# Recommender forward pass with history pooling, batch normalisation and Dice gates

A Trainium2 kernel in raw Bass, and a series of changes to it. Each change is traced through the code, then its result is given.

The kernel scores 2048 (item, user, history) samples in 16 batch tiles of 128, ordered by a per-sample `rank`. The Vector engine builds one-hot `places` from `rank`, and Tensor matmuls move each tile's keys into `rows_ps`; the Activation engine copies them into one half of `ranked`. Pool gathers user rows into a ring of 16 slots, the Vector engine scores them against `user_now`, the Activation engine scales them, and Tensor accumulates them in `pooled_ps`. Layer 1 runs per batch tile, batch normalisation with a sigmoid gate and layer 2 follow over column spans, a final dot product is taken per tile, and Pool scatters the results through `perm`. The engines are ordered only by explicit semaphore counts, and the eight PSUM banks are reused by several views.

## The inputs

The reference program's inputs, by name, type and shape:

~~~text
r_items: int32 [2048]
r_users: int32 [2048]
r_history_users: int32 [2048, 100]
L0_rec_item_table: float32 [12500, 128]
L0_rec_user_table: float32 [62500, 128]
L0_rec_W1: float32 [384, 1024]
L0_rec_b1: float32 [1024]
L0_rec_g1: float32 [1024]
L0_rec_be1: float32 [1024]
L0_rec_a1: float32 [1]
L0_rec_W2: float32 [1024, 512]
L0_rec_b2: float32 [512]
L0_rec_g2: float32 [512]
L0_rec_be2: float32 [512]
L0_rec_a2: float32 [1]
L0_rec_W3: float32 [512, 1]
L0_rec_b3: float32 [1]
~~~

## The kernel

This version passes the check below. Parts that the changes do not touch are left out, as marked.

~~~python
from contextlib import ExitStack
import concourse.bass as bass
from concourse import mybir
P = 128
F32 = mybir.dt.float32
I32 = mybir.dt.int32
ALU = mybir.AluOpType
ACT = mybir.ActivationFunctionType
AX_X = mybir.AxisListType.X
GROUP = 4
GROUPS = 4
RING = GROUP * GROUPS
MIN_SLOTS = 20
TOP = 8
OWN_SLOTS = 5
DICE_EPS = 0.001
BN_EPS = 1e-05
CHUNK = 256
FILLERS = 12
def recommender_kernel(nc, items, users, history, item_table, user_table, W1, b1, g1, be1, a1,
                       W2, b2, g2, be2, a2, W3, b3, out):
    B, HIST = history.shape
    N_ITEM, D = item_table.shape
    N_USER = user_table.shape[0]
    D_IN, D1 = W1.shape
    D2 = W2.shape[1]
    TILES = B // P
    KX, M1, M2 = D_IN // P, D1 // P, D2 // P
    spans = [(0, P), (P, P)] + [(b, CHUNK) for b in range(CHUNK, B, CHUNK)]
    N_SPANS = len(spans)
    NARROW = 2
    QUARTER = 4 * P
    Z_DVE = 3
    LOW, HIGH = HIST // 2, HIST - MIN_SLOTS
    BINS = HIGH - LOW + 1
    LAST, LAST_ITEM = N_USER - 1, N_ITEM - 1
    SLOTS = TILES * HIST
    COLS = SLOTS + HIST + 2 * RING
    PAIRS = SLOTS // GROUP + TILES + 1
    assert D == P and D_IN == 3 * P and B % CHUNK == 0 and TILES * P == B
    assert CHUNK == 2 * P and N_USER % 2 == 0 and BINS * TILES <= 512 and 2 * TILES * TILES <= 512
    with ExitStack() as ctx:
        def sb(name, shape, dt=F32):
            return ctx.enter_context(nc.sbuf_tensor(name, shape, dt))
        def sem(name):
            return ctx.enter_context(nc.semaphore(name))
# ... lines 47 to 51 left out
        PERSON, OUT = HIST, HIST + 1
        ROW = HIST + 3
# ... lines 54 to 59 left out
        own_places = [room.rearrange("p (s b) -> p s b", b=P)
                      for room in (wide[:, at:at + OWN_SLOTS * P], work[:, 3 * M1 * CHUNK - OWN_SLOTS * P:3 * M1 * CHUNK])]
        assert at + OWN_SLOTS * P <= 4 * B
        n_idx = TILES * HIST
        assert 2 * M1 == TILES
# ... lines 65 to 122 left out
        ranked = sb("ranked", [P, 2, ROW])
        own = sb("own", [P, 2, D])
        last_row = sb("last_row", [P, D])
        last_item = sb("last_item", [P, D])
# ... lines 127 to 134 left out
        ones = sb("ones", [P, P])
        n_par = 3 * M1 + 4 * M2
        par_rows = sb("par_rows", [n_par, P])
        par = sb("par", [P, n_par])
        alphas = sb("alphas", [P, 2])
        rest = sb("rest", [P, 2])
# ... lines 141 to 165 left out
        minus_arg = sb("minus_arg", [P, TILES])
        y_sum = sb("y_sum", [P, TILES])
        root_dry = sb("root_dry", [P, 1])
        y_col = sb("y_col", [P, TILES])
        b1c, g1c, be1c = (par[:, i * M1:(i + 1) * M1] for i in range(3))
        b2c, g2c, be2c, w3c = (par[:, 3 * M1 + i * M2:3 * M1 + (i + 1) * M2] for i in range(4))
        ps = ctx.enter_context(nc.psum_tensor("ps", [P, 8, 512], F32))
        most_ps = ps[0:1, 0, 0:2 * P].rearrange("p (i b) -> p i b", b=P)
        bins_ps = ps[:, 2, 0:BINS]
        before_ps = ps[:, 2, 64:64 + BINS]
        ids_neg = ps[:, 1, 0:2 * TILES]
        ids_slot = ps[:, 1, 32:32 + 2 * TILES]
        ids_in = ps[:, 1, 64:64 + 2 * TILES]
        lasts = ps[:, 1, 96:96 + TILES]
        lasts_cut = ps[:, 1, 112:112 + TILES]
        rank = ps[:, 0, 2 * P:2 * P + TILES]
        rank_bins = ps[:, 1, 144:144 + TILES]
        same = ps[:, 1, 256:512].rearrange("p (t u) -> p t u", u=TILES)
        own_slots = [ps[:, 3, i * TILES * TILES:(i + 1) * TILES * TILES].rearrange("p (s t) -> p s t", t=TILES) for i in range(2)]
        hist_sign = [ps[:, 4 + 2 * i:6 + 2 * i, :].rearrange("p a f -> p (a f)")[:, 0:n_idx // 2] for i in range(2)]
        in_bin = ps[:, 4, 0:BINS * TILES].rearrange("p (c t) -> p c t", t=TILES)
        rows_ps = ps[:, 6, 0:ROW]
        own_ps = ps[:, 7, 0:2 * D]
        filler_ps = ps[:, 7, 3 * P:4 * P]
        par_ps = ps[:, 2, 256:256 + n_par]
        pooled_ps = ps[:, 1, 0:P]
        l1_ps = ps[:, 2:4, :].rearrange("p a (m b) -> p (a m) b", b=P)
        user_now = ps[:, 4, 0:D]
        turn_ps = ps[:, 5, 0:2 * P]
        l2_ps = [ps[:, 2 * i:2 * i + 2, :].rearrange("p a (m b) -> p (a m) b", b=CHUNK) for i in range(2)]
        avg_ps = [ps[:, 4 + 3 * i, 0:CHUNK] for i in range(2)]
        inv_ps = [ps[:, 5, i * CHUNK:(i + 1) * CHUNK] for i in range(2)]
        var_ps = ps[:, 6, 0:2]
        turned_ps = [ps[:, i, :] for i in range(4)]
        weighted_ps = [ps[:, 4 + i, :] for i in range(4)]
        ids_loaded = sem("ids_loaded")
        hist_loaded = [sem(f"hist_loaded{i}") for i in range(2)]
        par_loaded = sem("par_loaded")
        alphas_loaded = sem("alphas_loaded")
        last_loaded = sem("last_loaded")
# ... lines 206 to 214 left out
        own_moved = [sem(f"own_moved{i}") for i in range(2)]
        own_landed = [sem(f"own_landed{i}") for i in range(2)]
        own_ranked = sem("own_ranked")
        signs_made = sem("signs_made")
# ... lines 219 to 229 left out
        plan_ready = sem("plan_ready")
        par_turned = sem("par_turned")
        par_ready = sem("par_ready")
        own_placed = [sem(f"own_placed{i}") for i in range(2)]
        rows_placed = sem("rows_placed")
        tile_kept = sem("tile_kept")
        slot_no_made = sem("slot_no_made")
        turned = sem("turned")
        both_kept = sem("both_kept")
        top_found = sem("top_found")
        keys_cut = sem("keys_cut")
        sorted_out = sem("sorted_out")
        idx_ready = sem("idx_ready")
        landed = [sem(f"landed{j}") for j in range(RING)]
        arrived = sem("arrived")
        stream_over = sem("stream_over")
        user_set = sem("user_set")
        item_set = sem("item_set")
        user_kept = sem("user_kept")
        last_dotted = sem("last_dotted")
        last_weighed = sem("last_weighed")
        last_ready = sem("last_ready")
        multiplied = sem("multiplied")
        dotted = sem("dotted")
        scored = sem("scored")
        slot_scaled = sem("slot_scaled")
        rows_free = sem("rows_free")
        end_scaled = sem("end_scaled")
        slot_summed = sem("slot_summed")
        pooled = sem("pooled")
        pooled_kept = sem("pooled_kept")
# ... lines 261 to 304 left out
        N_CONSTS = 15
        N_FIRST, N_IDENT = 3, 5
        def hold(eng, semaphore, value):
            if not isinstance(value, int):
                eng.wait_ge(semaphore, value)
                eng.sem_inc(passed, 1)
            elif value > 0:
                eng.wait_ge(semaphore, value)
        def end_of(eng, t):
            return eng.value_load(ends[0:1, t + 1:t + 2], min_val=MIN_SLOTS * (t + 1), max_val=HIST * (t + 1))
        def more_of(eng, i):
            return eng.value_load(more[0:1, i:i + 1], min_val=1, max_val=TILES - OWN_SLOTS)
        def pipelined(step):
            for i in range(N_SPANS + 5):
                step(i, lambda lag, i=i: 0 <= i - lag < N_SPANS)
        def chunk(c):
            return slice(spans[c][0], spans[c][0] + spans[c][1])
        def tiles_of(c):
            return range(spans[c][0] // P, (spans[c][0] + spans[c][1]) // P)
        def dev_of(c):
            return dev[c % 3][:, 0:M1 * spans[c][1]]
        def by_block(flat, m):
            return flat.rearrange("p (m b) -> p m b", m=m)
        def stats_of(c):
            return () if c == 0 else (0, slice(0, CHUNK)) if c == 1 else (c - 1, chunk(c))
        def by_other(c):
            return range(3, M1) if c == 0 else range(M1 - 2, M1)
        def others(c):
            return sum(len(by_other(x)) for x in range(1, c + 1))
# ... lines 334 to 355 left out
        def _(pool):
            nc.gpsimd.iota(col_no[:, :], [[1, P]], base=1, channel_multiplier=0,
                           allow_small_or_imprecise_dtypes=True).then_inc(consts_made, 1)
            nc.gpsimd.memset(goes_on[:, :], 1.0).then_inc(consts_made, 1)
            pool.wait_ge(consts_made, 2)
            nc.gpsimd.memset(goes_on.rearrange("p (i t) -> p i t", t=TILES)[:, :, 0:1], 0.0).then_inc(consts_made, 1)
            nc.gpsimd.memset(ident[:, :], 0.0).then_inc(consts_made, 1)
            pool.wait_ge(consts_made, N_IDENT - 1)
            nc.gpsimd.affine_select(out=ident[:, :], in_=ident[:, :], compare_op=ALU.not_equal, fill=1.0,
                                    base=0, pattern=[[-1, P]], channel_multiplier=1).then_inc(consts_made, 1)
# ... lines 366 to 374 left out
            nc.gpsimd.iota(people[:, :, PERSON], [[1, TILES]], base=0, channel_multiplier=TILES,
                           allow_small_or_imprecise_dtypes=True).then_inc(consts_made, 1)
            pool.wait_ge(consts_made, N_CONSTS - 2)
            nc.gpsimd.affine_select(out=not_before[:, :], in_=not_before[:, :], compare_op=ALU.is_ge, fill=0.0,
                                    base=0, pattern=[[-1, P]], channel_multiplier=1).then_inc(consts_made, 1)
# ... lines 380 to 383 left out
            def gather_own(i, of, idx):
                nc.gpsimd.indirect_dma_start(of, None, (user_table, item_table)[i],
                                             bass.IndirectOffsetOnAxis(idx, 0)).then_inc(own_landed[i], 16)
            for i in range(2):
                pool.wait_ge(own_found, i + 1)
                for s in range(OWN_SLOTS):
                    gather_own(i, own_rows[i][:, s, :], own_idx[:, s + i * TILES:s + i * TILES + 1])
                    if i == 0 and s == 0:
                        nc.gpsimd.iota(slot_no, [[1, COLS]], base=0, channel_multiplier=0,
                                       allow_small_or_imprecise_dtypes=True).then_inc(slot_no_made, 1)
            pool.wait_ge(most_ready, 1)
            for i in range(2):
                with pool.Fori(0, more_of(pool, i)) as s:
                    hold(pool, own_moved[i], s + 1)
                    nc.gpsimd.tensor_copy(next_idx[:, i:i + 1], own_idx[:, bass.ds(s + (i * TILES + OWN_SLOTS), 1)]).then_inc(next_found[i], 1)
                    hold(pool, next_found[i], s + 1)
                    gather_own(i, next_row[:, i, :], next_idx[:, i:i + 1])
            def gather(q, j):
                s = q * GROUP + j
                nc.gpsimd.indirect_dma_start(rows[:, s, :], None, user_table,
                                             bass.IndirectOffsetOnAxis(slot_idx[:, s:s + 1], 0)).then_inc(landed[s], 16)
            def relay(q, count):
                for j in range(GROUP):
                    pool.wait_ge(landed[q * GROUP + j], count)
                    pool.sem_inc(arrived if j == GROUP - 1 else passed, 1)
            for q in range(GROUPS):
                pool.wait_ge(idx_ready, q + 1)
                for j in range(GROUP):
                    gather(q, j)
                    if q and j == GROUP - 2:
                        relay(q - 1, 16)
            pool.wait_ge(plan_ready, 1)
            rings = (end_of(pool, TILES - 1) >> 4) + 1
            assert RING == 16
            with pool.Fori(1, rings) as r:
                for q in range(GROUPS):
                    hold(pool, idx_ready, GROUPS * r + (q + 1))
                    hold(pool, rows_free, GROUPS * r + (q - GROUPS + 1))
                    for j in range(GROUP):
                        gather(q, j)
                        if j == GROUP - 2:
                            if q:
                                relay(q - 1, 16 * r + 16)
                            else:
                                relay(GROUPS - 1, 16 * r)
            relay(GROUPS - 1, 16 * rings)
            pool.sem_inc(stream_over, 1)
            pool.wait_ge(bn_ready[0], 1)
            def normalise(c):
                for k in by_other(c):
                    nc.gpsimd.tensor_scalar(h1[:, k, chunk(c)], h1[:, k, chunk(c)], scale1[:, k:k + 1],
                                            shift1[:, k:k + 1], ALU.mult, ALU.add).then_inc(normed_other, 1)
            def step(i, live):
                if live(2) and i - 2 >= NARROW:
                    c = i - 2
                    pool.wait_ge(gated, c + 1)
                    nc.gpsimd.tensor_scalar(dev_of(c), dev_of(c), rest[:, 0:1], alphas[:, 0:1],
                                            ALU.mult, ALU.add).then_inc(mixed, 1)
                if live(-1):
                    normalise(i + 1)
            pipelined(step)
            pool.wait_ge(perm_kept, TILES)
            for t in range(TILES):
                pool.wait_ge(y_kept, t + 1)
                nc.gpsimd.indirect_dma_start(out, bass.IndirectOffsetOnAxis(perm[:, t:t + 1], 0),
                                             y_col[:, t:t + 1], None).then_inc(stored, 16)
            pool.wait_ge(stored, 16 * TILES)
        @block.vector
        def _(dve):
# ... lines 453 to 471 left out
            def find_own(i, c, n, at):
                square = [P, TILES, TILES]
                nc.vector.tensor_tensor(own_slots[i], ids_slot[:, c].unsqueeze(1).to_broadcast(square),
                                        col_no[:, 0:TILES].unsqueeze(2).to_broadcast(square), ALU.is_equal).then_inc(prep, 1)
                dve.wait_ge(prep, at + 1)
                by_slot = slot_part.rearrange("p (s t) -> p s t", t=TILES)
                nc.vector.tensor_tensor(by_slot, own_slots[i], ids_fix[:, c].unsqueeze(1).to_broadcast(square), ALU.mult).then_inc(prep, 1)
                dve.wait_ge(prep, at + 2)
                nc.vector.tensor_reduce(own_sum[:, c], by_slot, AX_X, ALU.add).then_inc(prep, 1)
                dve.wait_ge(prep, at + 3)
                nc.vector.tensor_copy(own_idx[:, c], own_sum[:, c]).then_inc(own_found, 1)
# ... lines 483 to 487 left out
            dve.wait_ge(prep, 17)
            nc.vector.tensor_scalar(more[:, :], most_f[:, :], -float(OWN_SLOTS), 1.0, ALU.add, ALU.max).then_inc(most_ready, 1)
            for i, c, n in both:
                nc.vector.tensor_scalar(people[:, :, OUT + i], ids_far[:, c], float(n - 1), None, ALU.is_ge).then_inc(flags_set, 1)
# ... lines 492 to 526 left out
            dve.wait_ge(prep, 29)
            nc.vector.tensor_tensor(rank, rank_bins, rank_row[:, :], ALU.add).then_inc(prep, 1)
            dve.wait_ge(prep, 30)
            def find_places(t, j):
                shape = [P, M1, P]
                nc.vector.scalar_tensor_tensor(places[:, :, j, :],
                                               rank.rearrange("p (m j) -> p m j", j=2)[:, :, j].unsqueeze(2).to_broadcast(shape),
                                               -float(t * P), col_no[:, 0:P].unsqueeze(1).to_broadcast(shape),
                                               ALU.add, ALU.is_equal).then_inc(places_found, 1)
            def find_own_places(i, t):
                shape = [P, OWN_SLOTS, P]
                nc.vector.scalar_tensor_tensor(own_places[i], own_rank[:, i, 0:OWN_SLOTS].unsqueeze(2).to_broadcast(shape),
                                               -float(t * P), col_no[:, 0:P].unsqueeze(1).to_broadcast(shape),
                                               ALU.add, ALU.is_equal).then_inc(own_places_found[i], 1)
                with dve.Fori(0, own_more[i]) as s:
                    hold(dve, more_used[i], own_more[i] * t + s + 1)
                    nc.vector.scalar_tensor_tensor(more_places[i][:, :], own_rank[:, i, bass.ds(s + OWN_SLOTS, 1)].to_broadcast([P, P]),
                                                   -float(t * P), col_no[:, 0:P],
                                                   ALU.add, ALU.is_equal).then_inc(more_found[i], 1)
# ... lines 546 to 557 left out
            def find_top(t, before):
                hold(dve, keys_cut, before)
                nc.vector.max(top[:, :], ranked[:, t % 2, 0:HIST]).then_inc(top_found, 1)
            def hand_top(col, before):
                hold(dve, top_found, before + 1)
                nc.vector.tensor_scalar(stream[:, bass.ds(col, TOP)], top[:, :], -1.0, float(LAST), ALU.mult, ALU.add).then_inc(sorted_out, 1)
            def cut_top(t, before):
                hold(dve, sorted_out, before + 1)
                of = ranked[:, t % 2, 0:HIST]
                nc.vector.match_replace(of, top[:, :], of, 0.0).then_inc(keys_cut, 1)
# ... lines 568 to 596 left out
            def slots_of(t):
                return dve.value_load(tile_slots[0:1, t:t + 1], min_val=MIN_SLOTS, max_val=HIST)
            def rounds_of(slots):
                return (slots + (TOP - 1)) >> 3
# ... lines 601 to 606 left out
            dve.wait_ge(par_turned, 1)
            nc.vector.tensor_copy(par[:, :], par_ps).then_inc(par_ready, 1)
            dve.wait_ge(alphas_loaded, 48)
            nc.vector.tensor_scalar(rest[:, :], alphas[:, :], -1.0, 1.0, ALU.mult, ALU.add).then_inc(par_ready, 1)
# ... lines 611 to 620 left out
            def layer1_stats(t):
                dve.wait_ge(l1_kept, M1 * (t + 1))
                for m in range(M1):
                    nc.vector.bn_stats(stats1[:, m, t, :], h1[:, m, t * P:(t + 1) * P]).then_inc(stats_done, 1)
            def weigh(g, t, op, bound, feed=False, round_no=None):
                hold(dve, arrived, g + 1)
                at = bass.ds((g & (GROUPS - 1)) * GROUP, GROUP)
                pair = bass.ds(g * GROUP + t * GROUP, GROUP)
                nc.vector.tensor_tensor(prod[:, :, :], rows[:, at, :], user_now.unsqueeze(1).to_broadcast([P, GROUP, D]),
                                        ALU.mult).then_inc(multiplied, 1)
                if round_no is not None:
# ... lines 632 to 641 left out
                    cut_top(t + 1, sorted_before[t] + round_no)
                if feed:
                    nc.vector.tensor_copy(slot_idx[:, at], stream[:, bass.ds(g * GROUP + RING, GROUP)]).then_inc(idx_ready, 1)
            next_slots = slots_of(1)
            sorted_before = [first_rounds]
            for t in range(TILES):
                last = t + 1 == TILES
                if t:
                    begin.append(dve.snap(begin[t] + next_slots))
                if t and not last:
                    next_slots = slots_of(t + 1)
                g0, g1 = begin[t] >> 2 if t else 0, begin[t + 1] >> 2
                assert GROUP == 4
                if t:
                    hold(dve, scored, g0 + t)
                dve.wait_ge(tile_kept, t + 1)
                for placed in own_placed:
                    dve.wait_ge(placed, t + 1)
                nc.vector.scalar_tensor_tensor(user_now, last_row[:, :], ranked[:, t % 2, OUT:OUT + 1], own_ps[:, 0:D],
                                               ALU.mult, ALU.add).then_inc(user_set, 1)
                dve.wait_ge(user_set, t + 1)
                nc.vector.tensor_tensor_reduce(last_prod[:, :], last_row[:, :], user_now, 1.0, 0.0,
                                               ALU.mult, ALU.add, last_score[:, :]).then_inc(last_dotted, 1)
                if t:
                    dve.wait_ge(turned, t)
                nc.vector.scalar_tensor_tensor(own[:, 0, :], last_row[:, :], ranked[:, t % 2, OUT:OUT + 1], own_ps[:, 0:D],
                                               ALU.mult, ALU.add).then_inc(user_kept, 1)
                nc.vector.scalar_tensor_tensor(own[:, 1, :], last_item[:, :], ranked[:, t % 2, OUT + 1:OUT + 2], own_ps[:, D:2 * D],
                                               ALU.mult, ALU.add).then_inc(item_set, 1)
                dve.wait_ge(last_dotted, t + 1)
                if t:
# ... lines 673 to 680 left out
                def group(r):
                    if isinstance(r, int) and not t:
                        return r
                    return (dve.snap(r + g0) if t else r).with_bounds(max_val=HIST * (t + 1) // GROUP - 1)
                from_begin = ends_f[:, t:t + 1]
                if last:
                    with dve.Fori(0, g1 - g0) as r:
                        weigh(group(r), t, ALU.is_ge, from_begin, True)
                else:
                    rounds = rounds_of(next_slots)
                    sorted_before.append(sorted_before[t] + rounds)
# ... lines 692 to 739 left out
            def step(i, live):
                if live(3):
                    c = i - 3
                    if c < NARROW:
# ... lines 744 to 746 left out
                        dve.wait_ge(mixed_first, c + 1)
                    else:
                        dve.wait_ge(mixed, c - NARROW + 1)
                    nc.vector.tensor_tensor(h1[:, :, chunk(c)], by_block(dev_of(c), M1), h1[:, :, chunk(c)],
# ... lines 751 to 841 left out
            def finish(t):
                dve.wait_ge(y_summed, t + 1)
                nc.vector.tensor_scalar(y_col[:, t:t + 1], y_sum[:, t:t + 1], rest2[:, 0:1], bias3[:, 0:1],
                                        ALU.mult, ALU.add).then_inc(y_kept, 1)
# ... lines 846 to 854 left out
        def _(act):
# ... lines 856 to 859 left out
                nc.scalar.activation(hist_sign[i], hist_raw[:, half], ACT.Sign, scale=2.0,
                                     bias=ones[:, 0:1]).then_inc(signs_made, 1)
            for i, half in enumerate(halves):
                act.wait_ge(hist_fixed, i + 1)
                nc.scalar.activation(hist_low[:, half], hist_fix[:, half], ACT.Relu, scale=-1.0,
                                     bias=half_no[:, 0:1]).then_inc(keys_low, 1)
            for i, half in enumerate(halves):
                act.wait_ge(keys_low, i + 1)
                nc.scalar.activation(people[:, i * M1:(i + 1) * M1, 0:HIST],
                                     hist_low[:, half].rearrange("p (t h) -> p t h", h=HIST), ACT.Relu, scale=-1.0,
                                     bias=last_no[:, 0:1]).then_inc(keys_fixed, 1)
            def keep_rows(t):
                act.wait_ge(rows_placed, t + 1)
                nc.scalar.activation(perm[:, t:t + 1], rows_ps[:, PERSON:PERSON + 1], ACT.Copy).then_inc(perm_kept, 1)
                if t >= 2:
                    act.wait_ge(user_kept, t - 1)
                    act.wait_ge(item_set, t - 1)
                nc.scalar.activation(ranked[:, t % 2, :], rows_ps, ACT.Copy).then_inc(tile_kept, 1)
            keep_rows(0)
            act.wait_ge(most_ready, 1)
            for i in range(2):
                act.sem_inc(own_moved[i], 1)
                with act.Fori(0, more_of(act, i)) as s:
                    hold(act, own_landed[i], s * 16 + (OWN_SLOTS + 1) * 16)
                    nc.scalar.activation(own_rows[i][:, bass.ds(s + OWN_SLOTS, 1), :], next_row[:, i, :], ACT.Copy).then_inc(own_moved[i], 1)
            keep_rows(1)
            act.wait_ge(last_loaded, 32)
            act.wait_ge(par_ready, 2)
            act.wait_ge(slot_no_made, 3)
            for k in range(M2):
                nc.scalar.activation(w3_diag[:, k, :], ident[:, :], ACT.Copy, scale=w3c[:, k:k + 1]).then_inc(w3_spread, 1)
            act.wait_ge(plan_ready, 1)
            begin = [0]
            def keep_layer1(t, first):
                act.wait_ge(l1_done, 2 * t + first // 4 + 1)
                if t == TILES - 1:
                    act.wait_ge(stats_done, M1 * t + first + 4)
                for m in range(first, first + 4):
                    nc.scalar.activation(h1[:, m, t * P:(t + 1) * P], l1_ps[:, m, :], ACT.Identity,
                                         bias=b1c[:, m:m + 1]).then_inc(l1_kept, 1)
            def scale_rows(g, t, after):
                hold(act, scored, g + (t + 1))
                for j in range(GROUP):
                    hold(act, slot_summed, g * GROUP + (t * GROUP + j - GROUP + 1 + GROUP))
                    nc.scalar.activation(scaled[:, j, :], rows[:, bass.ds((g & (GROUPS - 1)) * GROUP + j, 1), :], ACT.Copy,
                                         scale=score[:, bass.ds(g * GROUP + (t * GROUP + j), 1)]).then_inc(
                                             slot_scaled if j < GROUP - 1 else after, 1)
            for t in range(TILES):
                begin.append(end_of(act, t))
                g0, g1 = begin[t] >> 2 if t else 0, begin[t + 1] >> 2
                act.wait_ge(last_weighed, t + 1)
                if t:
                    act.wait_ge(pooled, t)
                nc.scalar.activation(last_scaled[:, :], last_row[:, :], ACT.Copy,
                                     scale=last_weight[:, 0:1]).then_inc(last_ready, 1)
                for i in range(3):
                    scale_rows(g0 + i, t, rows_free)
                    if i == 0:
                        act.wait_ge(turned, t + 1)
                        nc.scalar.activation(both_T[:, :], turn_ps, ACT.Copy).then_inc(both_kept, 1)
                    elif t:
                        keep_layer1(t - 1, 4 * i - 4)
                with act.Fori(g0 + 3, g1) as g:
                    scale_rows(g, t, rows_free)
                if t + 2 < TILES:
                    keep_rows(t + 2)
                scale_rows(g1, t, end_scaled)
                act.wait_ge(pooled, t + 1)
                nc.scalar.activation(pooled_T[:, :], pooled_ps, ACT.Copy).then_inc(pooled_kept, 1)
            nc.scalar.activation(root_dry[:, :], ones[:, 0:1], ACT.Sqrt)
            keep_layer1(TILES - 1, 0)
# ... lines 931 to 934 left out
            def normalise(c):
                for k in range(M1):
                    if k not in by_other(c):
                        nc.scalar.activation(h1[:, k, chunk(c)], h1[:, k, chunk(c)], ACT.Identity,
                                             bias=shift1[:, k:k + 1], scale=scale1[:, k:k + 1]).then_inc(normed_act, 1)
            normalise(0)
            def step(i, live):
                if live(2):
                    c = i - 2
                    n = len(tiles_of(c))
                    act.wait_ge(var_ready, c + 1)
                    if c >= 2:
                        act.wait_ge(inverted, c - 1)
                    nc.scalar.activation(root[c % 2][:, 0:n], var_ps[:, 0:n], ACT.Sqrt, bias=var_eps[:, 0:1]).then_inc(rooted, 1)
                if live(1):
                    c = i - 1
                    if c:
                        act.wait_ge(sq_summed, c)
                    else:
                        act.wait_ge(stream_over, 1)
                    act.wait_ge(dev_ready, c + 1)
                    nc.scalar.activation(dev_sq[:, 0:M1 * spans[c][1]], dev_of(c), ACT.Square).then_inc(squared, 1)
                if live(-1) and i == 0:
                    normalise(1)
                if live(2):
                    c = i - 2
                    act.wait_ge(arg_ready, c + 1)
                    nc.scalar.activation(dev_of(c), dev_of(c), ACT.Sigmoid).then_inc(gated, 1)
                if live(-1) and i:
                    normalise(i + 1)
                if live(4):
                    c = i - 4
                    w = spans[c][1]
                    for k in range(M2):
                        act.wait_ge(l2_done, 2 * c + k // 2 + 1)
# ... lines 970 to 989 left out
        def _(pe):
# ... lines 991 to 1000 left out
            for _ in range(FILLERS):
                nc.tensor.matmul(filler_ps, ident[:, :], not_before[:, :], start=True, stop=True)
            def place_keys(t, j):
                pe.wait_ge(places_found, 2 * t + 1 + j)
                if j == 0 and t:
                    pe.wait_ge(tile_kept, t)
                    pe.wait_ge(perm_kept, t)
                for m in range(M1):
                    mm = nc.tensor.matmul(rows_ps, places[:, m, j, :], people[:, 2 * m + j, :],
                                          start=(j == 0 and m == 0), stop=(j == 1 and m == M1 - 1), skip_group_check=True)
                if j == 1:
                    mm.then_inc(rows_placed, 1)
            def place_own(i, t):
                pe.wait_ge(own_places_found[i], t + 1)
                if t == 0:
                    hold(pe, own_moved[i], own_more[i] + 1)
                elif i == 0:
                    pe.wait_ge(user_kept, t)
                    pe.wait_ge(item_set, t)
                of = own_ps[:, i * D:(i + 1) * D]
                def first(s):
                    return nc.tensor.matmul(of, own_places[i][:, s, :], own_rows[i][:, s, :], start=(i == 0 and s == 0),
                                            stop=(i == 1 and s == OWN_SLOTS - 1), skip_group_check=True)
                first(0)
                with pe.Fori(0, own_more[i]) as s:
                    hold(pe, more_found[i], own_more[i] * t + s + 1)
                    nc.tensor.matmul(of, more_places[i][:, :], own_rows[i][:, bass.ds(s + OWN_SLOTS, 1), :], start=False, stop=False,
                                     skip_group_check=True).then_inc(more_used[i], 1)
                for s in range(1, OWN_SLOTS):
                    mm = first(s)
                mm.then_inc(own_placed[i], 1)
            for used in more_used:
                pe.sem_inc(used, 1)
            pe.wait_ge(keys_fixed, 2)
            pe.wait_ge(flags_set, 2)
# ... lines 1036 to 1039 left out
            pe.wait_ge(par_loaded, 16 * 7)
            nc.tensor.transpose(par_ps, par_rows[:, :], ident[0:n_par, 0:n_par]).then_inc(par_turned, 1)
            place_keys(1, 0)
            place_keys(1, 1)
# ... lines 1044 to 1046 left out
            begin = [0]
            pe.sem_inc(slot_summed, GROUP)
            def layer1_own(t, blocks):
                if blocks.start == 0:
                    pe.wait_ge(both_kept, t + 1)
                if t:
                    pe.wait_ge(l1_kept, M1 * (t - 1) + blocks.stop)
                for m in blocks:
                    for k, of in ((0, P), (2, 0)):
                        nc.tensor.matmul(l1_ps[:, m, :], w1[:, k, m * P:(m + 1) * P], both_T[:, of:of + P],
                                         start=(k == 0 and m == blocks.start), stop=False, skip_group_check=True)
            def layer1_pooled(t):
                pe.wait_ge(pooled_kept, t + 1)
                for m in range(M1):
                    mm = nc.tensor.matmul(l1_ps[:, m, :], w1[:, 1, m * P:(m + 1) * P], pooled_T[:, :],
                                          start=False, stop=True, skip_group_check=True)
                    if m % 4 == 3:
                        mm.then_inc(l1_done, 1)
            def add_rows(g, t, end):
                for j in range(GROUP):
                    if j < GROUP - 1:
                        hold(pe, slot_scaled, g * (GROUP - 1) + (t * (GROUP - 1) + j + 1))
                    elif end:
                        pe.wait_ge(end_scaled, t + 1)
                    else:
                        hold(pe, rows_free, g + 1)
                    nc.tensor.matmul(pooled_ps, scaled[:, j, :], ident[:, :], start=False, stop=False,
                                     skip_group_check=True).then_inc(slot_summed, 1)
            for t in range(TILES):
                begin.append(end_of(pe, t))
                g0, g1 = begin[t] >> 2 if t else 0, begin[t + 1] >> 2
                pe.wait_ge(last_ready, t + 1)
                if t:
# ... lines 1080 to 1082 left out
                add_rows(g0, t, False)
                pe.wait_ge(user_kept, t + 1)
                pe.wait_ge(item_set, t + 1)
                if t:
                    pe.wait_ge(both_kept, t)
                nc.tensor.transpose(turn_ps[:, 0:P], own[:, 0, :], ident[:, :])
                nc.tensor.transpose(turn_ps[:, P:2 * P], own[:, 1, :], ident[:, :]).then_inc(turned, 1)
                if t + 1 < TILES:
                    place_own(0, t + 1)
# ... lines 1092 to 1107 left out
                pe.wait_ge(slot_summed, g1 * GROUP + (t * GROUP + 2 * GROUP))
                pe.sem_inc(pooled, 1)
            layer1_pooled(TILES - 1)
            pe.wait_ge(w2_loaded, 16)
            pe.wait_ge(slot_no_made, 3)
            pe.wait_ge(l1_kept, M1 * TILES)
            def product(c, blocks):
                w = spans[c][1]
                for o in blocks:
                    for k in range(M1):
                        mm = nc.tensor.matmul(l2_ps[c % 2][:, o, 0:w], w2[:, k, o * P:(o + 1) * P], h1[:, k, chunk(c)],
                                              start=(k == 0), stop=(k == M1 - 1))
                    if o % 2:
                        mm.then_inc(l2_done, 1)
            def step(i, live):
                if live(1):
# ... lines 1124 to 1127 left out
                    if c < NARROW:
                        for k in (*range(M1 - len(by_other(c))), *by_other(c)):
                            if k in by_other(c):
                                pe.wait_ge(normed_other if c else normed_first, k - by_other(c).start + 1)
                            else:
                                pe.wait_ge(normed_act, sum(M1 - len(by_other(x)) for x in range(c)) + k + 1)
                            mm = nc.tensor.matmul(avg_ps[c % 2][:, 0:w], mean_of1[:, :], h1[:, k, chunk(c)],
                                                  start=(k == 0), stop=(k == M1 - 1))
                        mm.then_inc(avg_ready, 1)
                    else:
                        pe.wait_ge(col_summed, c - NARROW + 1)
                        nc.tensor.matmul(avg_ps[c % 2][:, 0:w], mean_of1[:, :], col_sum[:, 0:w], start=True, stop=True).then_inc(avg_ready, 1)
# ... lines 1140 to 1165 left out
            def turn(t):
                for k in range(M2):
                    mm = nc.tensor.transpose(turned_ps[t % 4][:, k * P:(k + 1) * P], h2[:, k, t * P:(t + 1) * P], ident[:, :])
                mm.then_inc(z_turned, 1)
            def weigh_turned(t):
                for k in range(M2):
                    mm = nc.tensor.matmul(weighted_ps[t % 4][:, k * P:(k + 1) * P], h2[:, k, t * P:(t + 1) * P], w3_diag[:, k, :],
                                          start=True, stop=True)
                mm.then_inc(z_weighted, 1)
# ... lines 1175 to 1194 left out
_INS = ['r_items', 'r_users', 'r_history_users', 'L0_rec_item_table', 'L0_rec_user_table', 'L0_rec_W1', 'L0_rec_b1',
        'L0_rec_g1', 'L0_rec_be1', 'L0_rec_a1', 'L0_rec_W2', 'L0_rec_b2', 'L0_rec_g2', 'L0_rec_be2', 'L0_rec_a2',
        'L0_rec_W3', 'L0_rec_b3']
_OUTS = [((2048, 1), 'float32')]
def kernel(**inputs):
# ... lines 1200 to 1205 left out
    for name in _INS:
        a = _np.ascontiguousarray(inputs[name])
        arrays[f"in_{name}_dram"] = a
        args.append(nc.dram_tensor(f"in_{name}_dram", a.shape, _mybir.dt.from_np(a.dtype), kind="ExternalInput").ap())
    for i, (shape, dtype) in enumerate(_OUTS):
        dt = _mybir.dt.from_np(_np.dtype(dtype))
        args.append(nc.dram_tensor(f"out_{i}_dram", shape, dt, kind="ExternalOutput").ap())
# ... lines 1213 to 1217 left out
~~~

## The check

Each version is built for the chip and then run in the instruction-level simulator with its race detector on. The run must end, and the outputs must be finite and agree with the reference within bounds. A version can fail by a data race (a PSUM bank conflict among them), a semaphore race, a deadlock, NaN or inf, wrong values, a read of memory that it has not written, or a refusal by the build. The simulator fills memory that was never written with NaN and refuses most reads of bytes that still belong to an earlier tile.

## Change 1, to the kernel above

This one passes the check and is taken as given; a later change starts from it.

~~~diff
--- before.py
+++ after.py
@@ -242,7 +242,6 @@
         idx_ready = sem("idx_ready")
         landed = [sem(f"landed{j}") for j in range(RING)]
         arrived = sem("arrived")
-        stream_over = sem("stream_over")
         user_set = sem("user_set")
         item_set = sem("item_set")
         user_kept = sem("user_kept")
@@ -427,7 +426,6 @@
                             else:
                                 relay(GROUPS - 1, 16 * r)
             relay(GROUPS - 1, 16 * rings)
-            pool.sem_inc(stream_over, 1)
             pool.wait_ge(bn_ready[0], 1)
             def normalise(c):
                 for k in by_other(c):
@@ -950,8 +948,6 @@
                     c = i - 1
                     if c:
                         act.wait_ge(sq_summed, c)
-                    else:
-                        act.wait_ge(stream_over, 1)
                     act.wait_ge(dev_ready, c + 1)
                     nc.scalar.activation(dev_sq[:, 0:M1 * spans[c][1]], dev_of(c), ACT.Square).then_inc(squared, 1)
                 if live(-1) and i == 0:
~~~

## Change 2, to the kernel above

This one passes the check and is taken as given; a later change starts from it.

~~~diff
--- before.py
+++ after.py
@@ -950,8 +950,6 @@
                     c = i - 1
                     if c:
                         act.wait_ge(sq_summed, c)
-                    else:
-                        act.wait_ge(stream_over, 1)
                     act.wait_ge(dev_ready, c + 1)
                     nc.scalar.activation(dev_sq[:, 0:M1 * spans[c][1]], dev_of(c), ACT.Square).then_inc(squared, 1)
                 if live(-1) and i == 0:
@@ -1015,7 +1013,7 @@
                 if t == 0:
                     hold(pe, own_moved[i], own_more[i] + 1)
                 elif i == 0:
-                    pe.wait_ge(user_kept, t)
+                    pe.wait_ge(user_set, t)
                     pe.wait_ge(item_set, t)
                 of = own_ps[:, i * D:(i + 1) * D]
                 def first(s):
~~~

## Change 3, on top of change 2

~~~diff
--- before.py
+++ after.py
@@ -1011,6 +1011,7 @@
             def place_own(i, t):
                 pe.wait_ge(own_places_found[i], t + 1)
                 if t == 0:
+                    pe.wait_ge(own_landed[i], OWN_SLOTS * 16)
                     hold(pe, own_moved[i], own_more[i] + 1)
                 elif i == 0:
                     pe.wait_ge(user_set, t)
~~~

The change adds to `place_own`, for the first tile, a Tensor engine wait for `own_landed[i]` to reach `OWN_SLOTS * 16`, ahead of the existing hold on `own_moved[i]`. Two things are to be checked: whether that `own_landed[i]` threshold has a definite meaning given the gathers into `next_row` that increment the same semaphore, and whether the two waits together cover every row of `own_rows[i]` that the matmuls read.

`gather_own` adds 16 to `own_landed[i]` for each gather: five into `own_rows[i]`, then at least one into `next_row`. The new wait asks for 80. The sixth gather is released by `act.sem_inc(own_moved[i], 1)` and takes the count from 80 to 96. Tensor's next line, `hold(pe, own_moved[i], own_more[i] + 1)`, needs a move that Activation makes behind `(OWN_SLOTS + 1) * 16`, which is 96.

Tensor signals nothing between its two waits, and it leaves the second only once the sixth gather has landed. The sixth increment therefore cannot be ordered after the first wait. The Trainium skill's DMA page states that transfers in flight on one semaphore can fill each other's count, so 80 does not identify the first five gathers. This is a semaphore race.

The rows themselves are covered. Activation's last move follows a count of 16 × (5 + `own_more[i]`), every gather included, and the second wait requires that move. A chip would read complete rows; the broken rule is the check's demand for an unambiguous wait.

Verdict: it fails with a semaphore race.

Result: the version failed with a semaphore race.

~~~text
SemaphoreRace: Pool (I-157) increments semaphore 118:own_landed0 from 80 to 96 and is not ordered after PE (I-14794)'s wait for it >= 80, which can be met by Pool (I-97) (incremented it to 16), Pool (I-101) (incremented it to 32), Pool (I-104) (incremented it to 48), Pool (I-107) (incremented it to 64), Pool (I-110) (incremented it to 80) and also by Pool (I-101) (incremented it to 32), Pool (I-104) (incremented it to 48), Pool (I-107) (incremented it to 64), Pool (I-110) (incremented it to 80) and this update: on hardware the wait may pass after either.
~~~

## Change 4, to the kernel above

~~~diff
--- before.py
+++ after.py
@@ -872,7 +872,7 @@
                 act.wait_ge(rows_placed, t + 1)
                 nc.scalar.activation(perm[:, t:t + 1], rows_ps[:, PERSON:PERSON + 1], ACT.Copy).then_inc(perm_kept, 1)
                 if t >= 2:
-                    act.wait_ge(user_kept, t - 1)
+                    act.wait_ge(user_set, t - 1)
                     act.wait_ge(item_set, t - 1)
                 nc.scalar.activation(ranked[:, t % 2, :], rows_ps, ACT.Copy).then_inc(tile_kept, 1)
             keep_rows(0)
~~~

The change makes `keep_rows` wait on `user_set` instead of `user_kept` before it overwrites a half of `ranked`, and leaves the wait on `item_set`. Two things are to be checked: whether the remaining waits cover the read of `ranked[:, t % 2, OUT:OUT + 1]` by the instruction that increments `user_kept`, and whether `find_top` and `cut_top` have finished with that half before it is overwritten.

In each tile the Vector engine issues, in this order, the instructions that increment `user_set`, `last_dotted`, `user_kept` and `item_set`. `keep_rows(t)` overwrites half `t % 2`, last filled for tile `t - 2`. That tile's `user_kept` instruction reads column `OUT` of the half, and the `item_set` instruction directly behind it reads column `OUT + 1`. The retained `act.wait_ge(item_set, t - 1)` is met by tile `t - 2`'s increment. The Trainium skill's PSUM page states that the VectorE queue is strict FIFO, so the read of `OUT` came first and `item_set` covers it. Replacing the `user_kept` wait gives up no Vector order.

`weigh` calls `cut_top(t + 1, ...)`, so tile `t - 2`'s half is sorted while tile `t - 3` is weighed; `first_rounds` precedes the loop for tile 0. Each cut follows its `find_top` through the holds on `top_found` and `sorted_out`. All of this stands ahead of tile `t - 2`'s `item_set` on the same queue. While tile `t - 2` is weighed, the cuts work on half `(t - 1) % 2`, the other one. The overwritten half is free.

Verdict: it passes the check.

Result: the version passed the check.

## Change 5, on top of change 1

~~~diff
--- before.py
+++ after.py
@@ -905,6 +905,10 @@
             for t in range(TILES):
                 begin.append(end_of(act, t))
                 g0, g1 = begin[t] >> 2 if t else 0, begin[t + 1] >> 2
+                act.wait_ge(user_set, t + 1)
+                if t:
+                    act.wait_ge(turned, t)
+                nc.scalar.activation(own[:, 0, :], user_now, ACT.Copy).then_inc(user_kept, 1)
                 act.wait_ge(last_weighed, t + 1)
                 if t:
                     act.wait_ge(pooled, t)
@@ -1011,7 +1015,7 @@
                 if t == 0:
                     hold(pe, own_moved[i], own_more[i] + 1)
                 elif i == 0:
-                    pe.wait_ge(user_kept, t)
+                    pe.wait_ge(user_set, t)
                     pe.wait_ge(item_set, t)
                 of = own_ps[:, i * D:(i + 1) * D]
                 def first(s):
~~~

The change adds an Activation engine copy of `user_now` into `own[:, 0, :]` that increments `user_kept`, and makes `place_own` wait on `user_set` instead of `user_kept`. Two things are to be checked: whether the Vector and Activation engines' writes of `own[:, 0, :]` are ordered against each other and the transposes, and whether every wait on `user_kept` implies the accesses it guards, given the increments from both engines.

The Vector engine still writes `own[:, 0, :]` in its `user_kept` instruction, and Activation now writes the same 128 columns behind `act.wait_ge(user_set, t + 1)`. Neither write awaits the other, which is one fault. `user_kept` gains two per tile, so `pe.wait_ge(user_kept, t + 1)` is met at `t` = 0 by either write alone, and from `t` = 1 by the 2`t` increments of earlier tiles. That is a second fault.

A third is met before both. `user_now` is `ps[:, 4, 0:D]`. Behind the instruction that raises `user_set`, the next Vector instruction is `tensor_tensor_reduce`, which reads `user_now` after `dve.wait_ge(user_set, t + 1)`. Activation's copy reads the same bank after the same count. One increment releases both, and Activation's wait on `last_weighed` stands below the copy. The Vector write of `own` is queued behind the reduction, so bank 4 is reached first.

The Trainium skill's PSUM page counts a ScalarE read against a VectorE read of one bank and quadrant as a collision that corrupts the reads. These two are unordered.

Verdict: it fails with a data race.

Result: the version failed with a data race.

~~~text
PsumBankConflict: PSUM bank conflict (core 0): Activation READ(ps) and the earlier DVE READ(ps) both use PSUM bank 4, partitions 0-31, and nothing orders them: the earlier instruction is DVE instruction #85 and engine Activation is only synchronized with DVE instructions through #84. Two engines may not access one 2048-byte PSUM bank within the same 32-partition quadrant at the same time, reads included and whether or not their bytes overlap (here partitions 0-127 on DVE and 0-127 on Activation): the bank is one single-ported RAM per partition and the hardware does not arbitrate. On trn2 the NEFF runs to completion and NRT reports TRAINIUM_NC_ERROR_TYPE_PSUM_COLLISION (NRT_EXEC_COMPLETED_WITH_ERR, code 1004), a colliding read can return corrupted data and a colliding Activation or DVE write is mostly dropped; measured for every pairing of a PE write, an Activation read or write and a DVE read or write in one block, clean across quadrants and across banks. Order the two with a semaphore wait, or put them on different banks. (neuron-cc's scheduler fences such pairs, in a pass concourse does not run; Tile serializes the accesses to each PSUM bank.)
[cut]
~~~
